# A change to a kernel

A Trainium2 kernel in raw Bass. Each change is traced through the code before it is run; then its result is given, and at the end why.

## The inputs

From the reference program:

~~~python
kernel_name = 'mk_prb_d1_jaxref_r8_58ccf2'
_drawn_inputs = setup_inputs
def setup_inputs(seed: int=0):
    np.random.seed(seed)
    _w = jnp.asarray
    def _L0_attn_setup():
        import jax, jax.numpy as jnp
        import numpy as np
        B, S, D = (2, 256, 256)
        N_HEADS, N_KV_HEADS = (16, 4)
        HEAD_DIM = D // N_HEADS
        def _apply_rope(xh, positions):
            Dh = xh.shape[-1]
            half = Dh // 2
            freqs = 1.0 / 10000.0 ** (jnp.arange(half, dtype=jnp.float32) / half)
            angles = positions[:, None].astype(jnp.float32) * freqs[None, :]
            cos, sin = (jnp.cos(angles), jnp.sin(angles))
            xp = xh.reshape(*xh.shape[:-1], half, 2)
            x0, x1 = (xp[..., 0], xp[..., 1])
            r0 = x0 * cos - x1 * sin
            r1 = x0 * sin + x1 * cos
            return jnp.stack([r0, r1], axis=-1).reshape(xh.shape)
        key = jax.random.key(seed)
        ks = jax.random.split(key, 5)
        x = jax.random.normal(ks[0], (B, S, D), dtype=jnp.float32)
        W_q = jax.random.normal(ks[1], (D, D), dtype=jnp.float32) * 0.02
        W_k = jax.random.normal(ks[2], (D, N_KV_HEADS * HEAD_DIM), dtype=jnp.float32) * 0.02
        W_v = jax.random.normal(ks[3], (D, N_KV_HEADS * HEAD_DIM), dtype=jnp.float32) * 0.02
        W_o = jax.random.normal(ks[4], (D, D), dtype=jnp.float32) * 0.02
        return {'x': x, 'W_q': W_q, 'W_k': W_k, 'W_v': W_v, 'W_o': W_o}
    _L0_attn_in = _L0_attn_setup()
    def _L0_ffn_setup():
        import jax, jax.numpy as jnp
        import numpy as np
        NUM_EXPERTS = 8
        TOP_K = 2
        HIDDEN = 256
        INTER = 256
        SWIGLU_LIMIT = 7.0
        BATCH, SEQ = (4, 256)
        key = jax.random.key(seed)
        k0, k1, k2, k3, k4 = jax.random.split(key, 5)
        x = jax.random.normal(k0, (BATCH, SEQ, HIDDEN), jnp.float32)
        Wr = jax.random.normal(k1, (HIDDEN, NUM_EXPERTS), jnp.float32) * 0.02
        Wg = jax.random.normal(k2, (NUM_EXPERTS, HIDDEN, INTER), jnp.float32) * 0.02
        Wu = jax.random.normal(k3, (NUM_EXPERTS, HIDDEN, INTER), jnp.float32) * 0.02
        Wd = jax.random.normal(k4, (NUM_EXPERTS, INTER, HIDDEN), jnp.float32) * 0.02
        return {'hidden_states': x, 'Wr': Wr, 'Wg': Wg, 'Wu': Wu, 'Wd': Wd}
    _L0_ffn_in = _L0_ffn_setup()
    _d = {'L0_attn_x': _L0_attn_in['x'], 'L0_attn_W_q': _L0_attn_in['W_q'], 'L0_attn_W_k': _L0_attn_in['W_k'], 'L0_attn_W_v': _L0_attn_in['W_v'], 'L0_attn_W_o': _L0_attn_in['W_o'], 'L0_ffn_Wr': _L0_ffn_in['Wr'], 'L0_ffn_Wg': _L0_ffn_in['Wg'], 'L0_ffn_Wu': _L0_ffn_in['Wu'], 'L0_ffn_Wd': _L0_ffn_in['Wd']}
    _x0 = _d['L0_attn_x']
    _d['L0_attn_x'] = jax.random.normal(jax.random.fold_in(jax.random.key(seed), 1), (2, 1024, 256), dtype=_x0.dtype)
    del _x0
    return _d
def setup_inputs(seed=0):
    import zlib
    import numpy as np
    out = dict(_drawn_inputs(seed))
    spreads = {}
    factors = {'L0_attn_W_q': 8.0,
     'L0_attn_W_k': 8.0,
     'L0_attn_W_v': 8.0,
     'L0_attn_W_o': 8.0,
     'L0_ffn_Wr': 5.458,
     'L0_ffn_Wg': 4.736,
     'L0_ffn_Wu': 4.683,
     'L0_ffn_Wd': 4.686}
    for name, (base, spread) in spreads.items():
        noise = np.random.default_rng([zlib.crc32(name.encode()), seed]).standard_normal(out[name].shape)
        drawn = base * np.exp(spread * noise) if base else spread * noise
        out[name] = jnp.asarray(drawn.astype(out[name].dtype))
    for name, factor in factors.items():
        out[name] = (out[name] * factor).astype(out[name].dtype)
    return out
~~~

## The kernel

This version passes the check below. Parts that the changes do not touch are left out, as marked.

~~~python
import math
from contextlib import ExitStack
import numpy as np
import concourse.bass as bass
from concourse import mybir
F32 = mybir.dt.float32
F32R = mybir.dt.float32r
I32 = mybir.dt.int32
U32 = mybir.dt.uint32
ALU = mybir.AluOpType
ACT = mybir.ActivationFunctionType
X_AXIS = mybir.AxisListType.X
P = 128
HD = 16
LN_EPS = 1e-5
CLAMP = 7.0
FAR = 3.0e38
def build(nc, x, w_q, w_k, w_v, w_o, w_r, w_g, w_u, w_d, cos_t, sin_t, out):
    B, S, D = x.shape
    C = D // P
    NH = w_q.shape[1] // HD
    KV = w_k.shape[1] // HD
    R = NH // KV
    E, _, F = w_g.shape
    NT = B * S // P
    ST_T = S // P
    G = B * KV
    HALF = S // 2
    KT = S // P
    QT = HALF // P
    TB = 4
    STACK = 4 * HD
    AUG = STACK + 2
    SLOTS = 2 * NT + E
    NA = R * QT * 2
# ... lines 36 to 39 left out
    q_hl = nc.dram_tensor("q_hl", [B, NH, 2 * HD, S], F32, kind="Internal").ap()
    k_st = nc.dram_tensor("k_st", [B, KV, STACK, S], F32, kind="Internal").ap()
    rows_in = nc.dram_tensor("rows_in", [SLOTS * P, D], F32, kind="Internal").ap()
    rows_out = nc.dram_tensor("rows_out", [SLOTS * P, D], F32, kind="Internal").ap()
    with ExitStack() as ctx:
        def sb(name, shape, dt=F32):
            return ctx.enter_context(nc.sbuf_tensor(name, shape, dt))
        def sem(name):
            return ctx.enter_context(nc.semaphore(name))
# ... lines 49 to 53 left out
                 .rearrange("p (r q) -> p r q", r=R) for i in range(2)]
        xs = sb("xs", [P, NT, D])
        xn = sb("xn", [P, NT, D])
        xn_st = [sb(f"xn_st{h}", [P, TB, D]) for h in range(2)]
        xn_t = [sb(f"xn_t{h}", [P, C, HALF]) for h in range(2)]
        wqk = sb("wqk", [P, C, (NH + KV) * HD])
        wvr = sb("wvr", [P, C, KV * HD + E])
        wo_s = sb("wo_s", [P, KV, D])
        cos_s = sb("cos_s", [P, S])
        sin_s = sb("sin_s", [P, S])
        rope_a = [sb(f"rope_a{m}", [P, HALF]) for m in range(3)]
        rope_b = [sb(f"rope_b{m}", [P, HALF]) for m in range(3)]
        rope_hi = [sb(f"rope_hi{m}", [P, HALF], F32R) for m in range(3)]
        rope_lo = [sb(f"rope_lo{m}", [P, HALF], F32R) for m in range(3)]
        stats = [sb(f"stats{h}", [P, TB, 6]) for h in range(2)]
        mean_var = [sb(f"mean_var{h}", [P, TB, 2]) for h in range(2)]
        std = [sb(f"std{h}", [P, TB]) for h in range(2)]
        rstd = [sb(f"rstd{h}", [P, TB]) for h in range(2)]
        eps = sb("eps", [P, 1])
        v_all = sb("v_all", [P, NT, KV * HD])
        ident = sb("ident", [P, P])
        earlier = sb("earlier", [P, P])
# ... lines 76 to 99 left out
        def in_spare(n, width):
            return spare[:, n * width:(n + 1) * width]
        rows = [in_spare(i, D) for i in range(2)]
# ... lines 103 to 106 left out
        y_s = [in_spare(10 + i, D) for i in range(2)]
        o_q = in_spare(6, HALF)
        o_n = in_spare(7, HALF)
        o_t = [in_spare(h, HALF) for h in range(2)]
        qa = [sb(f"qa{h}", [STACK, R, HALF], F32R) for h in range(2)]
        qb = [sb(f"qb{h}", [AUG, R, HALF], F32R) for h in range(2)]
        ka = [sb(f"ka{p}", [STACK, S], F32R) for p in range(2)]
        kb = [sb(f"kb{p}", [AUG, S], F32R) for p in range(2)]
        v_st = [sb(f"v_st{p}", [P, KT, 32]) for p in range(2)]
        mx = sb("mx", [P, R * QT, 2])
        neg_mx = sb("neg_mx", [P, R * QT])
        m_hi = [sb(f"m_hi{h}", [R * QT, P], F32R) for h in range(2)]
        m_lo = [sb(f"m_lo{h}", [R * QT, P], F32R) for h in range(2)]
# ... lines 120 to 123 left out
        bank = [ctx.enter_context(nc.psum_tensor(f"bank{i}", [P, 1024], F32)) for i in range(4)]
        def half_bank(i):
            return bank[i // 2][:, 512 * (i % 2):512 * (i % 2) + 512]
        tr_ps = [half_bank(0), half_bank(1)]
        vr_ps = half_bank(2)
        pj_ps = [half_bank(3), half_bank(4), half_bank(5)]
# ... lines 130 to 136 left out
        mx_ps = [half_bank(4), half_bank(5)]
        o_ps = half_bank(6)
        mt_ps = half_bank(7)
# ... lines 140 to 144 left out
        rows_zeroed = sem("rows_zeroed")
        pool_made = sem("pool_made")
        vec_made = sem("vec_made")
        dve_ln = sem("dve_ln")
        stats_ready = sem("stats_ready")
        std_ready = sem("std_ready")
        xn_ready = sem("xn_ready")
        xn_kept = sem("xn_kept")
        tr_ready = sem("tr_ready")
        xn_t_ready = sem("xn_t_ready")
        vr_ready = sem("vr_ready")
        vr_taken = sem("vr_taken")
        pj_ready = sem("pj_ready")
        pj_taken = sem("pj_taken")
# ... lines 159 to 161 left out
        rope_done = sem("rope_done")
        hi_ready = sem("hi_ready")
        lo_ready = sem("lo_ready")
        qk_stored = [sem(f"qk_stored{m}") for m in range(3)]
# ... lines 166 to 172 left out
        scattered = sem("scattered")
        rows_loaded = [sem(f"rows_loaded{i}") for i in range(2)]
        xt_ready = sem("xt_ready")
# ... lines 176 to 183 left out
        y_copied = sem("y_copied")
        y_stored = [sem(f"y_stored{i}") for i in range(2)]
        qa_loaded = [sem(f"qa_loaded{h}") for h in range(2)]
        qb_loaded = [sem(f"qb_loaded{h}") for h in range(2)]
        ka_loaded = [sem(f"ka_loaded{p}") for p in range(2)]
        kb_loaded = [sem(f"kb_loaded{p}") for p in range(2)]
        v_staged = sem("v_staged")
        mx_scored = sem("mx_scored")
        mx_taken = sem("mx_taken")
        neg_mx_ready = sem("neg_mx_ready")
        mt_ready = sem("mt_ready")
        m_hi_ready = sem("m_hi_ready")
        m_ready = sem("m_ready")
# ... lines 197 to 212 left out
        def _(sp):
            def load_x(b, h):
                t0 = b * ST_T + h * TB
                sp.dma_start(xs[:, t0:t0 + TB, :], xt[:, t0:t0 + TB, :]).then_inc(x_loaded[h], 16)
# ... lines 217 to 227 left out
            for b in range(B):
                for h in range(2):
                    n = 6 * b + 3 * h
                    cols = slice(h * HALF, (h + 1) * HALF)
                    for m in range(2):
                        sp.wait_ge(lo_ready, n + m + 1)
                        q_rows = q_hl[b, 8 * m:8 * m + 8, :, cols].rearrange("n (s d) q -> s n d q", s=2)
                        sp.dma_start(q_rows[0], rope_hi[m][:, :].bitcast(F32)).then_inc(qk_stored[m], 16)
                        sp.dma_start(q_rows[1], rope_lo[m][:, :].bitcast(F32)).then_inc(qk_stored[m], 16)
                    sp.wait_ge(lo_ready, n + 3)
                    for j, part in enumerate((rope_hi, rope_hi, rope_lo, rope_lo)):
                        sp.dma_start(k_st[b, :, HD * j:HD * (j + 1), cols],
                                     part[2][0:KV * HD, :].bitcast(F32)).then_inc(qk_stored[2], 16)
            def load_rows(t, i):
                sp.dma_start(rows[i][:, :], rows_in[bass.ts(t, P), :]).then_inc(rows_loaded[i], 16)
            def store_rows(t, i):
                sp.wait_ge(y_copied, t + 1)
                sp.dma_start(rows_out[bass.ts(t, P), :], y_s[i][:, :]).then_inc(y_stored[i], 16)
            sp.wait_ge(scattered, 16 * 2 * NT)
            load_rows(0, 0)
            load_rows(1, 1)
            with sp.Fori(0, SLOTS // 2 - 1) as j:
                for i in range(2):
                    sp.wait_ge(xt_ready, 2 * j + i + 1)
                    load_rows(2 * j + i + 2, i)
                    store_rows(2 * j + i, i)
            for i in range(2):
                store_rows(SLOTS - 2 + i, i)
            def load_q(dst, done, g, h):
                b, kv = g // KV, g % KV
                src = q_hl[b].rearrange("(r k) d q -> k d r q", k=KV)[kv][:, :, h * HALF:(h + 1) * HALF]
                for j in range(2):
                    sp.dma_start(dst[h][2 * HD * j:2 * HD * (j + 1), :, :].bitcast(F32), src).then_inc(done[h], 16)
            def load_k(dst, done, g, p):
                sp.dma_start(dst[p][0:STACK, :].bitcast(F32), k_st[g // KV, g % KV]).then_inc(done[p], 16)
            def load_m(h):
                for row, part in ((STACK, m_hi), (STACK + 1, m_lo)):
                    sp.dma_start(qb[h][row:row + 1, :, :].rearrange("o r (t c) -> o (r t) c", c=P).bitcast(F32),
                                 part[h][:, :].bitcast(F32)).then_inc(qb_loaded[h], 16)
# ... lines 267 to 273 left out
            for h in range(2):
                load_q(qb, qb_loaded, 0, h)
                sp.wait_ge(mx_scored, NA * (h + 1))
                load_q(qa, qa_loaded, 1, h)
                sp.wait_ge(m_ready, h + 1)
                load_m(h)
            def period(g, p, last):
                if not last:
                    sp.wait_ge(mx_scored, 2 * NA * (g + 1))
                    load_k(ka, ka_loaded, g + 2, p)
                sp.wait_ge(st_ready, 2 * KT * 2 * g + 1)
                load_k(kb, kb_loaded, g + 1, 1 - p)
                for h in range(2):
                    u = 2 * g + h
                    if not last:
                        sp.wait_ge(mx_scored, NA * (u + 3))
                        load_q(qa, qa_loaded, g + 2, h)
                    sp.wait_ge(st_ready, 2 * KT * (u + 1))
                    load_q(qb, qb_loaded, g + 1, h)
                    sp.wait_ge(m_ready, u + 3)
                    load_m(h)
# ... lines 295 to 298 left out
            def store(t, i):
                sp.wait_ge(fin_ready, t + 1)
                sp.dma_start(out_t[:, t, :], fin[i][:, :]).then_inc(stored[i], 16)
# ... lines 302 to 307 left out
        def _(pool):
            pool.memset(zeros[:, :], 0.0).then_inc(pool_made, 1)
            pool.memset(ident[:, :], 0.0).then_inc(pool_made, 1)
            pool.memset(earlier[:, :], 1.0).then_inc(pool_made, 1)
            pool.memset(ones[:, :], 1.0).then_inc(pool_made, 1)
            pool.wait_ge(pool_made, 4)
            pool.affine_select(out=ident[:, :], in_=ident[:, :], compare_op=ALU.not_equal, fill=1.0,
                               base=0, pattern=[[-1, P]], channel_multiplier=1).then_inc(pool_made, 1)
            pool.affine_select(out=earlier[:, :], in_=earlier[:, :], compare_op=ALU.is_gt, fill=0.0,
                               base=0, pattern=[[1, P]], channel_multiplier=-1).then_inc(pool_made, 1)
            pool.memset(eps[:, :], LN_EPS).then_inc(pool_made, 1)
            pool.iota(expert_no[:, :, :], pattern=[[0, 2 * NT], [1, E]], base=0, channel_multiplier=0,
                      allow_small_or_imprecise_dtypes=True).then_inc(pool_made, 1)
            pool.iota(limit[:, :, :], pattern=[[0, E], [P, NT]], base=0, channel_multiplier=0,
                      allow_small_or_imprecise_dtypes=True).then_inc(pool_made, 1)
            pool.iota(slot_no[:, :, :], pattern=[[1, SLOTS], [0, E]], base=0, channel_multiplier=0,
                      allow_small_or_imprecise_dtypes=True).then_inc(pool_made, 1)
            for p in range(2):
                pool.memset(v_st[p][:, :, HD + 1:], 0.0).then_inc(pool_made, 1)
                pool.memset(v_st[p][:, :, HD:HD + 1], 1.0).then_inc(pool_made, 1)
            pool.sem_inc(o_t_free, 2)
            pool.memset(wo_s[:, :, :], 0.0).then_inc(pool_made, 1)
            for b in range(B):
                for h in range(2):
                    k = 2 * b + h
                    pool.wait_ge(xn_ready, k + 1)
                    pool.tensor_copy(xn[:, bass.ds(b * ST_T + h * TB, TB), :], xn_st[h][:, :, :]).then_inc(xn_kept, 1)
                    for m in range(3):
                        rows_m = (P, P, KV * HD)[m]
                        pool.wait_ge(swapped, 3 * k + m + 1)
                        pool.tensor_tensor(rope_b[m][0:rows_m, :], rope_b[m][0:rows_m, :],
                                           sin_s[0:rows_m, h * HALF:(h + 1) * HALF], ALU.mult).then_inc(sin_done, 1)
            pool.wait_ge(places_ready, 1)
            pool.wait_ge(xn_kept, 2 * B)
            pool.wait_ge(rows_zeroed, 16)
            for n in range(2 * NT):
                pool.indirect_dma_start(
                    out=rows_in[:, :], out_offset=bass.IndirectOffsetOnAxis(ap=place_i[:, n:n + 1], axis=0),
                    in_=xn[:, n % NT, :], in_offset=None).then_inc(scattered, 16)
            def stage_v(g, p):
                pool.tensor_copy(v_st[p][:, :, 0:HD],
                                 v_all[:, (g // KV) * ST_T:(g // KV + 1) * ST_T, (g % KV) * HD:(g % KV + 1) * HD]).then_inc(v_staged, 1)
# ... lines 350 to 383 left out
        def _(act):
            for c in range(C):
                rows_c = slice(c * P, (c + 1) * P)
                act.dma_start(wqk[:, c, 0:NH * HD], w_q[rows_c, :]).then_inc(small_loaded, 16)
                act.dma_start(wqk[:, c, NH * HD:], w_k[rows_c, :]).then_inc(small_loaded, 16)
                act.dma_start(wvr[:, c, 0:KV * HD], w_v[rows_c, :]).then_inc(small_loaded, 16)
                act.dma_start(wvr[:, c, KV * HD:], w_r[rows_c, :]).then_inc(small_loaded, 16)
            act.dma_start(cos_s[:, :], cos_t).then_inc(small_loaded, 16)
            act.dma_start(sin_s[:, :], sin_t).then_inc(small_loaded, 16)
            act.wait_ge(pool_made, 15)
            for r in range(R):
                act.dma_start(wo_s[32 * r:32 * r + HD, :, :],
                              w_o.rearrange("(r k d) n -> r d k n", r=R, d=HD)[r]).then_inc(wo_loaded, 16)
            act.dma_start(rows_in.rearrange("(t p) d -> p t d", p=P),
                          zeros[:, :].unsqueeze(1).to_broadcast([P, SLOTS, D])).then_inc(rows_zeroed, 16)
            for b in range(B):
                for h in range(2):
                    k = 2 * b + h
                    act.wait_ge(stats_ready, k + 1)
                    act.activation(std[h][:, :], mean_var[h][:, :, 1], ACT.Sqrt, bias=eps[:, 0:1]).then_inc(std_ready, 1)
                    for c in range(C):
                        act.wait_ge(tr_ready, C * k + c + 1)
                        act.activation(xn_t[h][:, c, :], tr_ps[c], ACT.Copy).then_inc(xn_t_ready, 1)
                    for m in range(3):
                        rows_m = (P, P, KV * HD)[m]
                        act.wait_ge(pj_ready, 3 * k + m + 1)
                        act.wait_ge(lo_ready, 3 * k)
                        act.activation(rope_a[m][0:rows_m, :], pj_ps[m][0:rows_m, :], ACT.Copy).then_inc(pj_taken, 1)
                    for m in range(3):
                        rows_m = (P, P, KV * HD)[m]
                        act.wait_ge(rope_done, 3 * k + m + 1)
                        act.wait_ge(qk_stored[m], (32, 32, 64)[m] * k)
                        act.activation(rope_hi[m][0:rows_m, :], rope_a[m][0:rows_m, :], ACT.Copy).then_inc(hi_ready, 1)
            act.wait_ge(diff_ready, 1)
            act.activation(gate_t[:, 1, :], gate_t[:, 0, :], ACT.Exp).then_inc(gate_exp, 1)
            def expert(t, i, first, last):
                if not first:
                    act.wait_ge(ht_ready, t)
                    act.activation(act_t[1 - i][:, :, :].rearrange("p c n -> p (c n)"), ht_ps[1 - i][:, 0:F],
                                   ACT.Copy).then_inc(act_t_ready, 1)
                if not last:
                    act.wait_ge(xt_ready, t + 2)
                    act.activation(rows_t[1 - i][:, :, :].rearrange("p c n -> p (c n)"), xt_ps[1 - i][:, 0:D],
                                   ACT.Copy).then_inc(rows_t_ready, 1)
                act.wait_ge(gu_ready, t + 1)
                act.activation(act_g[i][:, :], gu_ps[i][:, 0:F], ACT.Silu).then_inc(silu_ready, 1)
# ... lines 430 to 465 left out
        def _(dve):
            dve.sem_inc(o_free, 1)
            for p in range(2):
                nc.vector.memset(kb[p][STACK:AUG, :].bitcast(F32), 1.0).then_inc(vec_made, 1)
            for b in range(B):
                for h in range(2):
                    k = 2 * b + h
                    t0 = b * ST_T + h * TB
                    N_LN = 3
                    dve.wait_ge(x_loaded[h], 16 * (b + 1))
                    for j in range(TB):
                        last = nc.vector.bn_stats(stats[h][:, j, :], xs[:, t0 + j, :])
                    last.then_inc(dve_ln, 1)
                    dve.wait_ge(dve_ln, N_LN * k + 1)
                    for j in range(TB):
                        last = nc.vector.bn_aggr(mean_var[h][:, j, :], stats[h][:, j, :])
                    last.then_inc(stats_ready, 1)
                    dve.wait_ge(std_ready, k + 1)
                    nc.vector.reciprocal(rstd[h][:, :], std[h][:, :]).then_inc(dve_ln, 1)
                    dve.wait_ge(dve_ln, N_LN * k + 2)
                    dve.wait_ge(stats_ready, k + 1)
                    dve.wait_ge(xn_kept, k - h)
                    dve.wait_ge(tr_ready, C * (k - h))
                    for j in range(TB):
                        last = nc.vector.tensor_scalar(xn_st[h][:, j, :], xs[:, t0 + j, :], mean_var[h][:, j, 0:1],
                                                       rstd[h][:, j:j + 1], ALU.subtract, ALU.mult)
                    last.then_inc(xn_ready, 1)
                    nc.vector.engine_nop().then_inc(dve_ln, 1)
                    dve.wait_ge(vr_ready, k + 1)
                    vr = vr_ps[:, 0:TB * (KV * HD + E)].rearrange("p (t n) -> p t n", t=TB)
                    nc.vector.tensor_copy(v_all[:, bass.ds(t0, TB), :], vr[:, :, 0:KV * HD]).then_inc(vr_taken, 1)
                    nc.vector.tensor_copy(logits[:, bass.ds(t0, TB), :], vr[:, :, KV * HD:]).then_inc(vr_taken, 1)
                    for m in range(3):
                        rows_m = (P, P, KV * HD)[m]
# ... lines 500 to 514 left out
                    for m in range(3):
# ... lines 516 to 518 left out
                        nc.vector.tensor_tensor(rope_lo[m][0:rows_m, :], rope_a[m][0:rows_m, :],
                                                rope_hi[m][0:rows_m, :].bitcast(F32), ALU.subtract).then_inc(lo_ready, 1)
            n_route = [0]
            def link(ins):
                ins.then_inc(route, 1)
                n_route[0] += 1
                dve.wait_ge(route, n_route[0])
            dve.wait_ge(vr_taken, 4 * B)
            numbers = expert_no[:, 0:NT, :]
            def pick(lg, k):
                link(nc.vector.tensor_reduce(top[:, k, :], lg[:, :, :], X_AXIS, ALU.max))
                link(nc.vector.tensor_tensor(cand[:, :, :], lg[:, :, :],
                                             top[:, k, :].unsqueeze(2).to_broadcast([P, NT, E]), ALU.is_ge))
                link(nc.vector.scalar_tensor_tensor(cand[:, :, :], cand[:, :, :], -float(E), numbers,
                                                    ALU.mult, ALU.add))
                link(nc.vector.tensor_reduce(choice[:, k, :], cand[:, :, :], X_AXIS, ALU.min))
                link(nc.vector.tensor_scalar(choice[:, k, :], choice[:, k, :], float(E), None, ALU.add))
                link(nc.vector.tensor_tensor(onehot[:, k, :, :], numbers,
                                             choice[:, k, :].unsqueeze(2).to_broadcast([P, NT, E]), ALU.is_equal))
# ... lines 538 to 581 left out
            link(nc.vector.tensor_scalar(gate_t[:, 2, :], gate_t[:, 1, :], 1.0, None, ALU.add))
            link(nc.vector.reciprocal(gate[:, 0, :], gate_t[:, 2, :]))
            nc.vector.tensor_tensor(gate[:, 1, :], gate_t[:, 1, :], gate[:, 0, :], ALU.mult).then_inc(gates_ready, 1)
            def expert(t, i):
                dve.wait_ge(silu_ready, t + 1)
                nc.vector.tensor_scalar(act_g[i][:, :], act_g[i][:, :], CLAMP, -CLAMP, ALU.min, ALU.max).then_inc(clip_done, 1)
                dve.wait_ge(clip_done, t + 1)
                nc.vector.tensor_tensor(act_h[i][:, :], gu_ps[i][:, F:2 * F], act_g[i][:, :], ALU.mult).then_inc(act_ready, 1)
            def take_y(t, i, reused):
                dve.wait_ge(y_ready, t + 1)
                if reused is not None:
                    dve.wait_ge(y_stored[i], reused)
                nc.vector.tensor_copy(y_s[i][:, :], y_ps[i][:, 0:D]).then_inc(y_copied, 1)
# ... lines 595 to 604 left out
                expert(2 * j + 1, 1)
                take_y(2 * j, 0, 16 * j)
            take_y(SLOTS - 1, 1, 16 * (SLOTS // 2 - 1))
            def maxima(v, h, n0):
                for a in range(NA):
                    dve.wait_ge(mx_scored, n0 + a + 1)
                    nc.vector.reduce_max(mx[:, a // 2, a % 2:a % 2 + 1], mx_ps[a % 2], axis=X_AXIS).then_inc(mx_taken, 1)
                dve.wait_ge(mx_taken, n0 + NA)
                nc.vector.tensor_reduce(neg_mx[:, :], mx[:, :, :], X_AXIS, ALU.max, negate=True).then_inc(neg_mx_ready, 1)
            def split_maxima(v, h, loaded):
                dve.wait_ge(mt_ready, v + 1)
                if loaded is not None:
                    dve.wait_ge(qb_loaded[h], loaded)
                nc.vector.tensor_copy(m_hi[h][:, :], mt_ps[0:R * QT, 0:P]).then_inc(m_hi_ready, 1)
                dve.wait_ge(m_hi_ready, v + 1)
                nc.vector.tensor_tensor(m_lo[h][:, :], mt_ps[0:R * QT, 0:P], m_hi[h][:, :].bitcast(F32),
                                        ALU.subtract).then_inc(m_ready, 1)
            def normalise(u, h):
                dve.wait_ge(products_done, KT * (u + 1))
                nc.vector.transpose(o_q[:, :], o_ps).then_inc(o_free, 1)
                dve.wait_ge(o_free, u + 2)
                o_b = o_q[:, :].rearrange("p (n d) -> p n d", d=32)
                n_b = o_n[:, :].rearrange("p (n d) -> p n d", d=32)
                nc.vector.reciprocal(rden[:, :], o_b[:, :, HD]).then_inc(norm, 1)
                dve.wait_ge(norm, 2 * u + 1)
                nc.vector.tensor_tensor(n_b[:, :, :], o_b[:, :, :],
                                        rden[:, :].unsqueeze(2).to_broadcast([P, HALF // 32, 32]), ALU.mult).then_inc(norm, 1)
                dve.wait_ge(norm, 2 * u + 2)
                dve.wait_ge(o_t_free, u + 1)
                nc.vector.transpose(o_t[h], o_n[:, :]).then_inc(attn_ready, 1)
            for h in range(2):
                maxima(h, h, NA * h)
                split_maxima(h, h, None)
            with dve.Fori(0, G - 1) as g:
                for h in range(2):
                    u = 2 * g + h
# ... lines 641 to 656 left out
        @block.tensor
        def _(pe):
            mm = nc.tensor.matmul
            pe.wait_ge(pool_made, 15)
            pe.wait_ge(small_loaded, 16 * (4 * C + 2))
            for b in range(B):
                for h in range(2):
                    k = 2 * b + h
                    pe.wait_ge(xn_ready, k + 1)
                    for c in range(C):
                        pe.wait_ge(xn_t_ready, C * k)
                        for j in range(TB):
                            last = nc.tensor.transpose(tr_ps[c][:, j * P:(j + 1) * P],
                                                       xn_st[h][:, j, c * P:(c + 1) * P], ident[:, :])
                        last.then_inc(tr_ready, 1)
                    pe.wait_ge(xn_t_ready, C * (k + 1))
                    pe.wait_ge(vr_taken, 2 * k)
                    NV = KV * HD + E
                    for j in range(TB):
                        for c in range(C):
                            last = mm(vr_ps[:, j * NV:(j + 1) * NV], xn_t[h][:, c, j * P:(j + 1) * P], wvr[:, c, :],
                                      start=(c == 0), stop=(c == C - 1))
                    last.then_inc(vr_ready, 1)
                    for m in range(3):
                        rows_m = (P, P, KV * HD)[m]
                        pe.wait_ge(pj_taken, 3 * k)
                        for c in range(C):
                            last = mm(pj_ps[m][0:rows_m, :], wqk[:, c, m * P:m * P + rows_m], xn_t[h][:, c, :],
                                      start=(c == 0), stop=(c == C - 1))
                        last.then_inc(pj_ready, 1)
            pe.wait_ge(choices_ready, 1)
            hot = onehot[:, :, :, :].rearrange("p k t e -> p (k t e)")
            mm(rank_ps[:, 0:2 * NT * E], earlier[:, :], hot, start=True, stop=True)
            mm(total_ps[:, 0:2 * NT * E], ones[:, :], hot, start=True, stop=True).then_inc(counts_ready, 1)
            def to_columns(t, i):
                for c in range(C):
                    last = nc.tensor.transpose(xt_ps[i][:, c * P:(c + 1) * P], rows[i][:, c * P:(c + 1) * P], ident[:, :])
                last.then_inc(xt_ready, 1)
            def gate_up(t, i):
                e = pe.value_load(slot_ei[0:1, bass.ds(t, 1)], min_val=0, max_val=E - 1)
# ... lines 697 to 713 left out
            def expert(t, i, first, last, old=True):
                gate_up(t, i)
                if not first:
                    act_columns(t - 1, 1 - i)
                if not last:
                    pe.wait_ge(rows_loaded[1 - i], 16 * ((t + 1) // 2 + 1) if isinstance(t, int) else old)
                    to_columns(t + 1, 1 - i)
                if not first:
                    down(t - 1, 1 - i, not isinstance(t, int) or t >= 3)
# ... lines 723 to 736 left out
            down(SLOTS - 1, 1, True)
            def score_max(h, p, a, n0):
                r, qt, kh = a // (2 * QT), a // 2 % QT, a % 2
                pe.wait_ge(mx_taken, n0 + a - 1)
                mm(mx_ps[a % 2], qa[h][:, r, qt * P:(qt + 1) * P], ka[p][:, kh * HALF:(kh + 1) * HALF],
                   start=True, stop=True).then_inc(mx_scored, 1)
            def turn_maxima(v):
                pe.wait_ge(neg_mx_ready, v + 1)
                nc.tensor.transpose(mt_ps[0:R * QT, 0:P], neg_mx[:, :], ident[:, :]).then_inc(mt_ready, 1)
            def scores(h, p, kt, s):
                for j in range(2):
                    if s is not None:
                        pe.wait_ge(exp_done, 2 * (s - 1) + j + 1)
                    for r in (2 * j, 2 * j + 1):
                        last = mm(st_ps[j][:, (r - 2 * j) * HALF:(r - 2 * j + 1) * HALF],
                                  kb[p][:, kt * P:(kt + 1) * P], qb[h][:, r, :], start=True, stop=True)
                    last.then_inc(st_ready, 1)
            def values(p, kt, s, u):
# ... lines 755 to 759 left out
                              start=(kt == 0), stop=(kt == KT - 1))
                last.then_inc(products_done, 1)
            pe.wait_ge(y_copied, SLOTS)
            pe.wait_ge(ka_loaded[0], 16)
            for h in range(2):
                pe.wait_ge(qa_loaded[h], 32)
                for a in range(NA):
                    r, qt, kh = a // (2 * QT), a // 2 % QT, a % 2
                    if NA * h + a >= 2:
                        pe.wait_ge(mx_taken, NA * h + a - 1)
                    mm(mx_ps[a % 2], qa[h][:, r, qt * P:(qt + 1) * P], ka[0][:, kh * HALF:(kh + 1) * HALF],
                       start=True, stop=True).then_inc(mx_scored, 1)
                turn_maxima(h)
            pe.wait_ge(vec_made, 2)
            pe.wait_ge(kb_loaded[0], 16)
            pe.wait_ge(qb_loaded[0], 64)
            scores(0, 0, 0, None)
            def group(g, p, last):
# ... lines 778 to 830 left out
NAMES = ["L0_attn_x", "L0_attn_W_q", "L0_attn_W_k", "L0_attn_W_v", "L0_attn_W_o",
         "L0_ffn_Wr", "L0_ffn_Wg", "L0_ffn_Wu", "L0_ffn_Wd"]
def kernel(**inputs):
# ... lines 834 to 839 left out
    args = [nc.dram_tensor(n, a.shape, F32, kind="ExternalInput").ap() for n, a in arrays.items()]
    out = nc.dram_tensor("out", arrays["in_L0_attn_x"].shape, F32, kind="ExternalOutput").ap()
# ... lines 842 to 845 left out
~~~

## The check

Each version is built for the chip and then run in the instruction-level simulator with its race detector on. The run must end, and the outputs must be finite and agree with the reference within bounds. A version can fail by a data race, a semaphore race, a deadlock, NaN or inf, wrong values, a read of memory that it has not written, or a refusal by the build. The simulator fills memory that was never written with NaN and refuses most reads of bytes that still belong to an earlier tile. The race detector takes semaphore waits and drains, with what follows from them, as order. Queue order serves between TensorE's matmuls and transposes, except in the row-tile case below; on another engine it does not order a compute instruction's write after an earlier compute instruction's read, whatever the distance. It also counts as data races, when nothing orders them, two engines on one PSUM bank and 32-partition quadrant, reads included; two matmuls from different row tiles of one tiling mode into one bank and quadrant; and two Pool instructions in which different Q7 cores both read or both write the same 16 partitions, the cores being counted from each operand's start partition. A wait on an engine's compute instruction covers its earlier compute instructions. Most reads of SBUF or PSUM bytes last written under another tensor's name are refused, padding included.

## Change 1, to the kernel above

~~~diff
--- before.py
+++ after.py
@@ -54,7 +54,6 @@
                  .rearrange("p (r q) -> p r q", r=R) for i in range(2)]
         xs = sb("xs", [P, NT, D])
         xn = sb("xn", [P, NT, D])
-        xn_st = [sb(f"xn_st{h}", [P, TB, D]) for h in range(2)]
         xn_t = [sb(f"xn_t{h}", [P, C, HALF]) for h in range(2)]
         wqk = sb("wqk", [P, C, (NH + KV) * HD])
         wvr = sb("wvr", [P, C, KV * HD + E])
@@ -108,10 +107,10 @@
         o_q = in_spare(6, HALF)
         o_n = in_spare(7, HALF)
         o_t = [in_spare(h, HALF) for h in range(2)]
-        qa = [sb(f"qa{h}", [STACK, R, HALF], F32R) for h in range(2)]
-        qb = [sb(f"qb{h}", [AUG, R, HALF], F32R) for h in range(2)]
-        ka = [sb(f"ka{p}", [STACK, S], F32R) for p in range(2)]
-        kb = [sb(f"kb{p}", [AUG, S], F32R) for p in range(2)]
+        qa = [sb(f"qa{h}", [P, R, HALF], F32R) for h in range(2)]
+        qb = [sb(f"qb{h}", [P, R, HALF], F32R) for h in range(2)]
+        ka = [sb(f"ka{p}", [P, S], F32R) for p in range(2)]
+        kb = [sb(f"kb{p}", [P, S], F32R) for p in range(2)]
         v_st = [sb(f"v_st{p}", [P, KT, 32]) for p in range(2)]
         mx = sb("mx", [P, R * QT, 2])
         neg_mx = sb("neg_mx", [P, R * QT])
@@ -145,11 +144,11 @@
         rows_zeroed = sem("rows_zeroed")
         pool_made = sem("pool_made")
         vec_made = sem("vec_made")
+        stacks_padded = sem("stacks_padded")
         dve_ln = sem("dve_ln")
         stats_ready = sem("stats_ready")
         std_ready = sem("std_ready")
         xn_ready = sem("xn_ready")
-        xn_kept = sem("xn_kept")
         tr_ready = sem("tr_ready")
         xn_t_ready = sem("xn_t_ready")
         vr_ready = sem("vr_ready")
@@ -238,21 +237,6 @@
                     for j, part in enumerate((rope_hi, rope_hi, rope_lo, rope_lo)):
                         sp.dma_start(k_st[b, :, HD * j:HD * (j + 1), cols],
                                      part[2][0:KV * HD, :].bitcast(F32)).then_inc(qk_stored[2], 16)
-            def load_rows(t, i):
-                sp.dma_start(rows[i][:, :], rows_in[bass.ts(t, P), :]).then_inc(rows_loaded[i], 16)
-            def store_rows(t, i):
-                sp.wait_ge(y_copied, t + 1)
-                sp.dma_start(rows_out[bass.ts(t, P), :], y_s[i][:, :]).then_inc(y_stored[i], 16)
-            sp.wait_ge(scattered, 16 * 2 * NT)
-            load_rows(0, 0)
-            load_rows(1, 1)
-            with sp.Fori(0, SLOTS // 2 - 1) as j:
-                for i in range(2):
-                    sp.wait_ge(xt_ready, 2 * j + i + 1)
-                    load_rows(2 * j + i + 2, i)
-                    store_rows(2 * j + i, i)
-            for i in range(2):
-                store_rows(SLOTS - 2 + i, i)
             def load_q(dst, done, g, h):
                 b, kv = g // KV, g % KV
                 src = q_hl[b].rearrange("(r k) d q -> k d r q", k=KV)[kv][:, :, h * HALF:(h + 1) * HALF]
@@ -277,6 +261,21 @@
                 load_q(qa, qa_loaded, 1, h)
                 sp.wait_ge(m_ready, h + 1)
                 load_m(h)
+            def load_rows(t, i):
+                sp.dma_start(rows[i][:, :], rows_in[bass.ts(t, P), :]).then_inc(rows_loaded[i], 16)
+            def store_rows(t, i):
+                sp.wait_ge(y_copied, t + 1)
+                sp.dma_start(rows_out[bass.ts(t, P), :], y_s[i][:, :]).then_inc(y_stored[i], 16)
+            sp.wait_ge(scattered, 16 * 2 * NT)
+            load_rows(0, 0)
+            load_rows(1, 1)
+            with sp.Fori(0, SLOTS // 2 - 1) as j:
+                for i in range(2):
+                    sp.wait_ge(xt_ready, 2 * j + i + 1)
+                    load_rows(2 * j + i + 2, i)
+                    store_rows(2 * j + i, i)
+            for i in range(2):
+                store_rows(SLOTS - 2 + i, i)
             def period(g, p, last):
                 if not last:
                     sp.wait_ge(mx_scored, 2 * NA * (g + 1))
@@ -310,7 +309,8 @@
             pool.memset(ident[:, :], 0.0).then_inc(pool_made, 1)
             pool.memset(earlier[:, :], 1.0).then_inc(pool_made, 1)
             pool.memset(ones[:, :], 1.0).then_inc(pool_made, 1)
-            pool.wait_ge(pool_made, 4)
+            pool.memset(wo_s[:, :, :], 0.0).then_inc(pool_made, 1)
+            pool.wait_ge(pool_made, 5)
             pool.affine_select(out=ident[:, :], in_=ident[:, :], compare_op=ALU.not_equal, fill=1.0,
                                base=0, pattern=[[-1, P]], channel_multiplier=1).then_inc(pool_made, 1)
             pool.affine_select(out=earlier[:, :], in_=earlier[:, :], compare_op=ALU.is_gt, fill=0.0,
@@ -325,20 +325,20 @@
             for p in range(2):
                 pool.memset(v_st[p][:, :, HD + 1:], 0.0).then_inc(pool_made, 1)
                 pool.memset(v_st[p][:, :, HD:HD + 1], 1.0).then_inc(pool_made, 1)
+            pool.wait_ge(pool_made, 15)
+            for n, q in enumerate(qa + qb):
+                pool.memset(q[STACK:P, :, :].bitcast(F32), 0.0).then_inc(stacks_padded, 1)
+                pool.wait_ge(stacks_padded, n + 1)
             pool.sem_inc(o_t_free, 2)
-            pool.memset(wo_s[:, :, :], 0.0).then_inc(pool_made, 1)
             for b in range(B):
                 for h in range(2):
                     k = 2 * b + h
-                    pool.wait_ge(xn_ready, k + 1)
-                    pool.tensor_copy(xn[:, bass.ds(b * ST_T + h * TB, TB), :], xn_st[h][:, :, :]).then_inc(xn_kept, 1)
                     for m in range(3):
                         rows_m = (P, P, KV * HD)[m]
                         pool.wait_ge(swapped, 3 * k + m + 1)
                         pool.tensor_tensor(rope_b[m][0:rows_m, :], rope_b[m][0:rows_m, :],
                                            sin_s[0:rows_m, h * HALF:(h + 1) * HALF], ALU.mult).then_inc(sin_done, 1)
             pool.wait_ge(places_ready, 1)
-            pool.wait_ge(xn_kept, 2 * B)
             pool.wait_ge(rows_zeroed, 16)
             for n in range(2 * NT):
                 pool.indirect_dma_start(
@@ -390,30 +390,36 @@
                 act.dma_start(wvr[:, c, KV * HD:], w_r[rows_c, :]).then_inc(small_loaded, 16)
             act.dma_start(cos_s[:, :], cos_t).then_inc(small_loaded, 16)
             act.dma_start(sin_s[:, :], sin_t).then_inc(small_loaded, 16)
-            act.wait_ge(pool_made, 15)
+            act.wait_ge(pool_made, 8)
             for r in range(R):
                 act.dma_start(wo_s[32 * r:32 * r + HD, :, :],
                               w_o.rearrange("(r k d) n -> r d k n", r=R, d=HD)[r]).then_inc(wo_loaded, 16)
             act.dma_start(rows_in.rearrange("(t p) d -> p t d", p=P),
                           zeros[:, :].unsqueeze(1).to_broadcast([P, SLOTS, D])).then_inc(rows_zeroed, 16)
-            for b in range(B):
-                for h in range(2):
-                    k = 2 * b + h
-                    act.wait_ge(stats_ready, k + 1)
-                    act.activation(std[h][:, :], mean_var[h][:, :, 1], ACT.Sqrt, bias=eps[:, 0:1]).then_inc(std_ready, 1)
-                    for c in range(C):
-                        act.wait_ge(tr_ready, C * k + c + 1)
-                        act.activation(xn_t[h][:, c, :], tr_ps[c], ACT.Copy).then_inc(xn_t_ready, 1)
-                    for m in range(3):
-                        rows_m = (P, P, KV * HD)[m]
-                        act.wait_ge(pj_ready, 3 * k + m + 1)
-                        act.wait_ge(lo_ready, 3 * k)
-                        act.activation(rope_a[m][0:rows_m, :], pj_ps[m][0:rows_m, :], ACT.Copy).then_inc(pj_taken, 1)
-                    for m in range(3):
-                        rows_m = (P, P, KV * HD)[m]
-                        act.wait_ge(rope_done, 3 * k + m + 1)
-                        act.wait_ge(qk_stored[m], (32, 32, 64)[m] * k)
-                        act.activation(rope_hi[m][0:rows_m, :], rope_a[m][0:rows_m, :], ACT.Copy).then_inc(hi_ready, 1)
+            def copy_columns(k):
+                for c in range(C):
+                    act.wait_ge(tr_ready, C * k + c + 1)
+                    if k >= 2:
+                        act.wait_ge(pj_ready, 3 * (k - 1))
+                    act.activation(xn_t[k % 2][:, c, :], tr_ps[c], ACT.Copy).then_inc(xn_t_ready, 1)
+            for k in range(2 * B):
+                act.wait_ge(stats_ready, k + 1)
+                act.activation(std[k % 2][:, :], mean_var[k % 2][:, :, 1], ACT.Sqrt, bias=eps[:, 0:1]).then_inc(std_ready, 1)
+                if k == 1:
+                    copy_columns(0)
+            for k in range(2 * B):
+                if k < 2 * B - 1:
+                    copy_columns(k + 1)
+                for m in range(3):
+                    rows_m = (P, P, KV * HD)[m]
+                    act.wait_ge(pj_ready, 3 * k + m + 1)
+                    act.wait_ge(lo_ready, 3 * (k - 1) + m + 1 if k else 0)
+                    act.activation(rope_a[m][0:rows_m, :], pj_ps[m][0:rows_m, :], ACT.Copy).then_inc(pj_taken, 1)
+                for m in range(3):
+                    rows_m = (P, P, KV * HD)[m]
+                    act.wait_ge(rope_done, 3 * k + m + 1)
+                    act.wait_ge(qk_stored[m], (32, 32, 64)[m] * k)
+                    act.activation(rope_hi[m][0:rows_m, :], rope_a[m][0:rows_m, :], ACT.Copy).then_inc(hi_ready, 1)
             act.wait_ge(diff_ready, 1)
             act.activation(gate_t[:, 1, :], gate_t[:, 0, :], ACT.Exp).then_inc(gate_exp, 1)
             def expert(t, i, first, last):
@@ -466,12 +472,16 @@
         def _(dve):
             dve.sem_inc(o_free, 1)
             for p in range(2):
+                nc.vector.memset(kb[p][STACK:P, :].bitcast(F32), 0.0).then_inc(vec_made, 1)
+                nc.vector.memset(ka[p][STACK:P, :].bitcast(F32), 0.0).then_inc(vec_made, 1)
+            dve.wait_ge(vec_made, 4)
+            for p in range(2):
                 nc.vector.memset(kb[p][STACK:AUG, :].bitcast(F32), 1.0).then_inc(vec_made, 1)
             for b in range(B):
                 for h in range(2):
                     k = 2 * b + h
                     t0 = b * ST_T + h * TB
-                    N_LN = 3
+                    N_LN = 2
                     dve.wait_ge(x_loaded[h], 16 * (b + 1))
                     for j in range(TB):
                         last = nc.vector.bn_stats(stats[h][:, j, :], xs[:, t0 + j, :])
@@ -484,13 +494,14 @@
                     nc.vector.reciprocal(rstd[h][:, :], std[h][:, :]).then_inc(dve_ln, 1)
                     dve.wait_ge(dve_ln, N_LN * k + 2)
                     dve.wait_ge(stats_ready, k + 1)
-                    dve.wait_ge(xn_kept, k - h)
-                    dve.wait_ge(tr_ready, C * (k - h))
                     for j in range(TB):
-                        last = nc.vector.tensor_scalar(xn_st[h][:, j, :], xs[:, t0 + j, :], mean_var[h][:, j, 0:1],
+                        last = nc.vector.tensor_scalar(xn[:, t0 + j, :], xs[:, t0 + j, :], mean_var[h][:, j, 0:1],
                                                        rstd[h][:, j:j + 1], ALU.subtract, ALU.mult)
                     last.then_inc(xn_ready, 1)
-                    nc.vector.engine_nop().then_inc(dve_ln, 1)
+            for b in range(B):
+                for h in range(2):
+                    k = 2 * b + h
+                    t0 = b * ST_T + h * TB
                     dve.wait_ge(vr_ready, k + 1)
                     vr = vr_ps[:, 0:TB * (KV * HD + E)].rearrange("p (t n) -> p t n", t=TB)
                     nc.vector.tensor_copy(v_all[:, bass.ds(t0, TB), :], vr[:, :, 0:KV * HD]).then_inc(vr_taken, 1)
@@ -523,6 +534,7 @@
                 ins.then_inc(route, 1)
                 n_route[0] += 1
                 dve.wait_ge(route, n_route[0])
+            dve.wait_ge(pool_made, 11)
             dve.wait_ge(vr_taken, 4 * B)
             numbers = expert_no[:, 0:NT, :]
             def pick(lg, k):
@@ -582,6 +594,23 @@
             link(nc.vector.tensor_scalar(gate_t[:, 2, :], gate_t[:, 1, :], 1.0, None, ALU.add))
             link(nc.vector.reciprocal(gate[:, 0, :], gate_t[:, 2, :]))
             nc.vector.tensor_tensor(gate[:, 1, :], gate_t[:, 1, :], gate[:, 0, :], ALU.mult).then_inc(gates_ready, 1)
+            def maxima(v, h, n0):
+                for a in range(NA):
+                    dve.wait_ge(mx_scored, n0 + a + 1)
+                    nc.vector.reduce_max(mx[:, a // 2, a % 2:a % 2 + 1], mx_ps[a % 2], axis=X_AXIS).then_inc(mx_taken, 1)
+                dve.wait_ge(mx_taken, n0 + NA)
+                nc.vector.tensor_reduce(neg_mx[:, :], mx[:, :, :], X_AXIS, ALU.max, negate=True).then_inc(neg_mx_ready, 1)
+            def split_maxima(v, h, loaded):
+                dve.wait_ge(mt_ready, v + 1)
+                if loaded is not None:
+                    dve.wait_ge(qb_loaded[h], loaded)
+                nc.vector.tensor_copy(m_hi[h][:, :], mt_ps[0:R * QT, 0:P]).then_inc(m_hi_ready, 1)
+                dve.wait_ge(m_hi_ready, v + 1)
+                nc.vector.tensor_tensor(m_lo[h][:, :], mt_ps[0:R * QT, 0:P], m_hi[h][:, :].bitcast(F32),
+                                        ALU.subtract).then_inc(m_ready, 1)
+            for h in range(2):
+                maxima(h, h, NA * h)
+                split_maxima(h, h, None)
             def expert(t, i):
                 dve.wait_ge(silu_ready, t + 1)
                 nc.vector.tensor_scalar(act_g[i][:, :], act_g[i][:, :], CLAMP, -CLAMP, ALU.min, ALU.max).then_inc(clip_done, 1)
@@ -605,20 +634,6 @@
                 expert(2 * j + 1, 1)
                 take_y(2 * j, 0, 16 * j)
             take_y(SLOTS - 1, 1, 16 * (SLOTS // 2 - 1))
-            def maxima(v, h, n0):
-                for a in range(NA):
-                    dve.wait_ge(mx_scored, n0 + a + 1)
-                    nc.vector.reduce_max(mx[:, a // 2, a % 2:a % 2 + 1], mx_ps[a % 2], axis=X_AXIS).then_inc(mx_taken, 1)
-                dve.wait_ge(mx_taken, n0 + NA)
-                nc.vector.tensor_reduce(neg_mx[:, :], mx[:, :, :], X_AXIS, ALU.max, negate=True).then_inc(neg_mx_ready, 1)
-            def split_maxima(v, h, loaded):
-                dve.wait_ge(mt_ready, v + 1)
-                if loaded is not None:
-                    dve.wait_ge(qb_loaded[h], loaded)
-                nc.vector.tensor_copy(m_hi[h][:, :], mt_ps[0:R * QT, 0:P]).then_inc(m_hi_ready, 1)
-                dve.wait_ge(m_hi_ready, v + 1)
-                nc.vector.tensor_tensor(m_lo[h][:, :], mt_ps[0:R * QT, 0:P], m_hi[h][:, :].bitcast(F32),
-                                        ALU.subtract).then_inc(m_ready, 1)
             def normalise(u, h):
                 dve.wait_ge(products_done, KT * (u + 1))
                 nc.vector.transpose(o_q[:, :], o_ps).then_inc(o_free, 1)
@@ -632,9 +647,6 @@
                 dve.wait_ge(norm, 2 * u + 2)
                 dve.wait_ge(o_t_free, u + 1)
                 nc.vector.transpose(o_t[h], o_n[:, :]).then_inc(attn_ready, 1)
-            for h in range(2):
-                maxima(h, h, NA * h)
-                split_maxima(h, h, None)
             with dve.Fori(0, G - 1) as g:
                 for h in range(2):
                     u = 2 * g + h
@@ -657,37 +669,56 @@
         @block.tensor
         def _(pe):
             mm = nc.tensor.matmul
-            pe.wait_ge(pool_made, 15)
+            pe.wait_ge(pool_made, 7)
+            def columns(k):
+                pe.wait_ge(xn_ready, k + 1)
+                for c in range(C):
+                    if k:
+                        pe.wait_ge(xn_t_ready, C * (k - 1) + c + 1)
+                    for j in range(TB):
+                        last = nc.tensor.transpose(tr_ps[c][:, j * P:(j + 1) * P],
+                                                   xn[:, k * TB + j, c * P:(c + 1) * P], ident[:, :])
+                    last.then_inc(tr_ready, 1)
+            NV = KV * HD + E
+            columns(0)
             pe.wait_ge(small_loaded, 16 * (4 * C + 2))
-            for b in range(B):
-                for h in range(2):
-                    k = 2 * b + h
-                    pe.wait_ge(xn_ready, k + 1)
+            for k in range(2 * B):
+                h = k % 2
+                if k < 2 * B - 1:
+                    columns(k + 1)
+                pe.wait_ge(xn_t_ready, C * (k + 1))
+                pe.wait_ge(vr_taken, 2 * k)
+                for j in range(TB):
                     for c in range(C):
-                        pe.wait_ge(xn_t_ready, C * k)
-                        for j in range(TB):
-                            last = nc.tensor.transpose(tr_ps[c][:, j * P:(j + 1) * P],
-                                                       xn_st[h][:, j, c * P:(c + 1) * P], ident[:, :])
-                        last.then_inc(tr_ready, 1)
-                    pe.wait_ge(xn_t_ready, C * (k + 1))
-                    pe.wait_ge(vr_taken, 2 * k)
-                    NV = KV * HD + E
-                    for j in range(TB):
-                        for c in range(C):
-                            last = mm(vr_ps[:, j * NV:(j + 1) * NV], xn_t[h][:, c, j * P:(j + 1) * P], wvr[:, c, :],
-                                      start=(c == 0), stop=(c == C - 1))
-                    last.then_inc(vr_ready, 1)
-                    for m in range(3):
-                        rows_m = (P, P, KV * HD)[m]
-                        pe.wait_ge(pj_taken, 3 * k)
-                        for c in range(C):
-                            last = mm(pj_ps[m][0:rows_m, :], wqk[:, c, m * P:m * P + rows_m], xn_t[h][:, c, :],
-                                      start=(c == 0), stop=(c == C - 1))
-                        last.then_inc(pj_ready, 1)
+                        last = mm(vr_ps[:, j * NV:(j + 1) * NV], xn_t[h][:, c, j * P:(j + 1) * P], wvr[:, c, :],
+                                  start=(c == 0), stop=(c == C - 1))
+                last.then_inc(vr_ready, 1)
+                for m in range(3):
+                    rows_m = (P, P, KV * HD)[m]
+                    pe.wait_ge(pj_taken, 3 * (k - 1) + m + 1 if k else 0)
+                    for c in range(C):
+                        last = mm(pj_ps[m][0:rows_m, :], wqk[:, c, m * P:m * P + rows_m], xn_t[h][:, c, :],
+                                  start=(c == 0), stop=(c == C - 1))
+                    last.then_inc(pj_ready, 1)
             pe.wait_ge(choices_ready, 1)
             hot = onehot[:, :, :, :].rearrange("p k t e -> p (k t e)")
             mm(rank_ps[:, 0:2 * NT * E], earlier[:, :], hot, start=True, stop=True)
             mm(total_ps[:, 0:2 * NT * E], ones[:, :], hot, start=True, stop=True).then_inc(counts_ready, 1)
+            def turn_maxima(v):
+                pe.wait_ge(neg_mx_ready, v + 1)
+                nc.tensor.transpose(mt_ps[0:R * QT, 0:P], neg_mx[:, :], ident[:, :]).then_inc(mt_ready, 1)
+            pe.wait_ge(vec_made, 6)
+            pe.wait_ge(stacks_padded, 4)
+            pe.wait_ge(ka_loaded[0], 16)
+            for h in range(2):
+                pe.wait_ge(qa_loaded[h], 32)
+                for a in range(NA):
+                    r, qt, kh = a // (2 * QT), a // 2 % QT, a % 2
+                    if NA * h + a >= 2:
+                        pe.wait_ge(mx_taken, NA * h + a - 1)
+                    mm(mx_ps[a % 2], qa[h][:, r, qt * P:(qt + 1) * P], ka[0][:, kh * HALF:(kh + 1) * HALF],
+                       start=True, stop=True).then_inc(mx_scored, 1)
+                turn_maxima(h)
             def to_columns(t, i):
                 for c in range(C):
                     last = nc.tensor.transpose(xt_ps[i][:, c * P:(c + 1) * P], rows[i][:, c * P:(c + 1) * P], ident[:, :])
@@ -740,9 +771,6 @@
                 pe.wait_ge(mx_taken, n0 + a - 1)
                 mm(mx_ps[a % 2], qa[h][:, r, qt * P:(qt + 1) * P], ka[p][:, kh * HALF:(kh + 1) * HALF],
                    start=True, stop=True).then_inc(mx_scored, 1)
-            def turn_maxima(v):
-                pe.wait_ge(neg_mx_ready, v + 1)
-                nc.tensor.transpose(mt_ps[0:R * QT, 0:P], neg_mx[:, :], ident[:, :]).then_inc(mt_ready, 1)
             def scores(h, p, kt, s):
                 for j in range(2):
                     if s is not None:
@@ -760,17 +788,6 @@
                               start=(kt == 0), stop=(kt == KT - 1))
                 last.then_inc(products_done, 1)
             pe.wait_ge(y_copied, SLOTS)
-            pe.wait_ge(ka_loaded[0], 16)
-            for h in range(2):
-                pe.wait_ge(qa_loaded[h], 32)
-                for a in range(NA):
-                    r, qt, kh = a // (2 * QT), a // 2 % QT, a % 2
-                    if NA * h + a >= 2:
-                        pe.wait_ge(mx_taken, NA * h + a - 1)
-                    mm(mx_ps[a % 2], qa[h][:, r, qt * P:(qt + 1) * P], ka[0][:, kh * HALF:(kh + 1) * HALF],
-                       start=True, stop=True).then_inc(mx_scored, 1)
-                turn_maxima(h)
-            pe.wait_ge(vec_made, 2)
             pe.wait_ge(kb_loaded[0], 16)
             pe.wait_ge(qb_loaded[0], 64)
             scores(0, 0, 0, None)
~~~

### Trace

**Step 1. Hunks in order.** Constants: C=2, NT=16, TB=4, B=2, KV=4, R=4, QT=4, KT=8, E=8, SLOTS=40, NA=32, STACK=64, AUG=66.
- `xn_st` goes; LayerNorm writes `xn` directly.
- `qa`, `qb`, `ka`, `kb` grow to 128 partitions.
- `stacks_padded` is new and `xn_kept` goes.
- SP: the expert row loop moves behind the first maxima loads.
- Pool: the `wo_s` memset moves up, pads are written on `qa`/`qb`, and the copy to `xn` goes.
- ACT: waits `pool_made` 8; the loop is skewed by `copy_columns`.
- DVE: pads on `ka`/`kb`; LN is split from rope; N_LN=2; the nop goes; `pool_made` 11 is waited; maxima for group 0 move ahead of the experts.
- PE: `pool_made` 7, `columns(k)` one ahead, early maxima on banks 4, 5, 7.

**Step 2. `pool_made` counts.** The order is zeros 1, ident 2, earlier 3, ones 4, wo_s 5, two selects 6 and 7, eps 8, iotas 9 to 11, v_st 12 to 15. PE at 7 has ident, earlier and ones. ACT at 8 has eps, zeros and wo_s, which are all it needs. DVE at 11 has the three iotas before `numbers` is read. The v_st constants (12 to 15) lie before `pool.wait_ge(pool_made, 15)`, and PE waits `stacks_padded` 4 behind that. All counts fit.

**Step 3. Pool pads.** `q[STACK:P]` starts at partition 64, so core 0 serves 64 to 79, which core 4 serves in full-width memsets. Do they conflict? Pool waits `pool_made` 15 before, and `stacks_padded` n+1 after each of four. The next Pool compute, on `rope_b`, follows the wait for 4. Ordered. The Trainium skill's GPSIMD page asks for such a semaphore wait where a Pool instruction reads partitions that a different core wrote in the preceding one; for two writes the rule is the check's.

**Step 4. Are all 128 operand rows written?** `ka`, `kb` rows 64 to 127: DVE zeros, `vec_made` 1 to 4. Then `dve.wait_ge(vec_made, 4)` and ones on `kb` rows 64 and 65, 5 and 6. `qa`, `qb` rows 64 to 127: Pool zeros. PE waits `vec_made` 6 and `stacks_padded` 4 before the first maximum. Rows 0 to 63 come by DMA and do not overlap the pads. `load_m` rewrites `qb` rows 64 and 65: it waits `m_ready`, from DVE behind `mt_ready`, from PE behind `stacks_padded` 4. Ordered. Zero times zero adds nothing to the scores; the maxima ignore rows past 64 and the scores see ones against m_hi and m_lo as before. SBUF bytes per partition do not change for these; `xn_st` frees 8 KiB.

**Step 5. LN loop without the nop.** At k=2, `mean_var[0]` and `rstd[0]` are rewritten; the k=0 `tensor_scalar` read them. Is that write ordered? The wait is `dve_ln` 2k+1 = 5, whose fifth increment comes from the k=2 `bn_stats`, issued after that `tensor_scalar`, and the wait covers earlier DVE work. `stats[0]` is rewritten before that wait, but its reader `bn_aggr` k=0 is covered by `stats_ready` 1. `std[0]` at k=2: ACT waits `stats_ready` 3, later than `reciprocal` k=0. Closed.

**Step 6. ACT and PE skew, deadlock.** ACT: Sqrt 0, Sqrt 1, copy 0, Sqrt 2, Sqrt 3. Copy 0 needs `tr_ready` 1 and 2, from `columns(0)`, which needs `xn_ready` 1 only. DVE finishes k=0..3 on the four roots.
Then ACT k=0 takes copy 1; PE k=0 gives `columns(1)` after `xn_t_ready` 1 and 2, then vr and pj 1 to 3. ACT takes pj, rope follows. ACT k=1: copy 2 needs `pj_ready` 3, already met, and `tr_ready` 5, 6 from PE k=1, whose `columns(2)` needs `xn_t_ready` 3, 4 from copy 1. PE k=1 pj waits `pj_taken` 1, 2, 3. ACT k=2: copy 3 needs `pj_ready` 6. PE k=3 has no columns left and ACT k=3 no copy. No cycle.

**Step 7. Overwrites in the skew.** `xn_t[0]` at k=2 waits `pj_ready` 3, so all k=0 readers, vr included, are done. `tr_ps[c]` waits the copy of the same c. `rope_a[m]` waits `lo_ready` 3(k-1)+m+1, the last printed reader of that m; ACT's own hi read is ahead of it because lo reads `rope_hi`. `vr_ps` waits `vr_taken` 2k. `pj_ps[m]` waits ACT's copy; formerly `xn_ready` also put DVE's previous rope ahead. If DVE read `pj_ps` in the partly left-out rope lines this would matter; the printed copy to `rope_a` is its only printed reader. Left there.

**Step 8. `xn` readers.** Tile `k * TB + j` equals t0 + j since t0 = 4k. The scatter waits `places_ready`, which comes at the end of the routing chain; its increment is left out, but DVE's route writes the places, and those follow all LN writes. No one rewrites `xn` in printed lines before SP's wait for `scattered`.

**Step 9. Early maxima on PSUM.** `mx_ps` is half banks 4 and 5, last held by `pj_ps[1]` and `[2]`. PE has passed `choices_ready`, behind DVE's rope and so behind ACT's copies. Could DVE still be reading `rank_ps` or `total_ps` when the first two maxima are written? Nothing waits on that read, so it turns on their banks, which are left out; only 4 or 5 would collide. Bank 7 is safe: `turn_maxima` waits `neg_mx_ready`, issued by DVE after routing. Unresolved, but banks 6 and 7, or 0 and 1, would be clean.

**Step 10. Expert banks after the maxima.** `to_columns(0)` needs `rows_loaded`; SP issues that load after `m_ready` 2, so DVE has finished with `mx_ps` and `mt_ps`. Ordered. `scores` still waits `y_copied` SLOTS.

**Step 11. Deadlock in the new order.** SP waits `mx_scored` 32, `m_ready` 1, 64, 2, then `scattered`. PE's maxima need SP's loads, issued before those waits, and DVE's `mx_taken`. DVE reaches maxima after `gates_ready`, needing `pool_made` 11, `counts_ready` and `gate_exp` on the way. Pool scatters independently. Then experts run on all engines in the same order. `qa_loaded` reaches 64 only after `mx_scored` of that half, past PE's wait for 32. No loop, no premature count. `mx` rewritten by the second maxima is behind `mt_ready` 1, hence behind the reduce.

**Step 12. Weighing.** No printed line fails. The riskiest new access is the early write of banks 4 and 5; against earlier `pj` readers `pe.wait_ge(choices_ready, 1)` closes it, and against later expert use SP's `m_ready` wait does. The remainder is the banks of `rank_ps`/`total_ps` and the rope lines; a fault there would be a data race. The forecast is a pass.

Verdict before the run: it passes the check (chance of passing: 79 in 100).

### Result

The version passed the check.

## Why change 1 passed

A near version failed with a data race:

~~~text
RaceCondition: Serialization hazard (Pool instruction with Q7 core 4 writing SBUF partitions 64-79 then Pool instruction with Q7 core 0 writing SBUF partitions 64-79): the earlier instruction is Pool instruction #19 and engine Pool is only synchronized with Pool instructions through #8 when the current instruction issues; two Q7 cores both reading, or both writing, the same 16 SBUF partitions at the same time can corrupt data and hang the Pool engine (seen on trn2 hardware). Make the Pool engine wait for the earlier instruction's completion before it issues the current one.
Earlier instruction:
[cut]
~~~

From that version to this one:

~~~diff
--- before.py
+++ after.py
@@ -310,5 +310,6 @@
             pool.memset(earlier[:, :], 1.0).then_inc(pool_made, 1)
             pool.memset(ones[:, :], 1.0).then_inc(pool_made, 1)
-            pool.wait_ge(pool_made, 4)
+            pool.memset(wo_s[:, :, :], 0.0).then_inc(pool_made, 1)
+            pool.wait_ge(pool_made, 5)
             pool.affine_select(out=ident[:, :], in_=ident[:, :], compare_op=ALU.not_equal, fill=1.0,
                                base=0, pattern=[[-1, P]], channel_multiplier=1).then_inc(pool_made, 1)
@@ -325,9 +326,9 @@
                 pool.memset(v_st[p][:, :, HD + 1:], 0.0).then_inc(pool_made, 1)
                 pool.memset(v_st[p][:, :, HD:HD + 1], 1.0).then_inc(pool_made, 1)
+            pool.wait_ge(pool_made, 15)
             for n, q in enumerate(qa + qb):
                 pool.memset(q[STACK:P, :, :].bitcast(F32), 0.0).then_inc(stacks_padded, 1)
                 pool.wait_ge(stacks_padded, n + 1)
             pool.sem_inc(o_t_free, 2)
-            pool.memset(wo_s[:, :, :], 0.0).then_inc(pool_made, 1)
             for b in range(B):
                 for h in range(2):
@@ -390,5 +391,5 @@
             act.dma_start(cos_s[:, :], cos_t).then_inc(small_loaded, 16)
             act.dma_start(sin_s[:, :], sin_t).then_inc(small_loaded, 16)
-            act.wait_ge(pool_made, 15)
+            act.wait_ge(pool_made, 8)
             for r in range(R):
                 act.dma_start(wo_s[32 * r:32 * r + HD, :, :],
@@ -534,4 +535,5 @@
                 n_route[0] += 1
                 dve.wait_ge(route, n_route[0])
+            dve.wait_ge(pool_made, 11)
             dve.wait_ge(vr_taken, 4 * B)
             numbers = expert_no[:, 0:NT, :]
@@ -668,6 +670,5 @@
         def _(pe):
             mm = nc.tensor.matmul
-            pe.wait_ge(pool_made, 15)
-            pe.wait_ge(small_loaded, 16 * (4 * C + 2))
+            pe.wait_ge(pool_made, 7)
             def columns(k):
                 pe.wait_ge(xn_ready, k + 1)
@@ -681,4 +682,5 @@
             NV = KV * HD + E
             columns(0)
+            pe.wait_ge(small_loaded, 16 * (4 * C + 2))
             for k in range(2 * B):
                 h = k % 2
~~~

The riskiest place is the new Pool memset on `q[STACK:P, :, :]`. It starts at partition 64, so Q7 core 0 writes partitions 64-79, which core 4 writes in a full-width memset. `pool.wait_ge(pool_made, 15)` keeps it right: all fifteen Pool instructions that raise `pool_made`, the `v_st` memsets and the moved `wo_s` memset included, are complete before the first pad. `pool.wait_ge(stacks_padded, n + 1)` then closes each pad against the next Pool compute.

The near version has no such wait before the pads; its last printed Pool wait is `pool.wait_ge(pool_made, 4)`. Its message names core 4 writing partitions 64-79, then core 0 writing the same, with Pool known complete only through #8 while the earlier writer is #19. That earlier writer is likely a `v_st` memset, the last full-width writes ahead of the pads; the message is cut before naming it.

There `wo_s` was the fifteenth increment and stood behind the pads, so a wait for 15 before them could not have been met. The memset now stands ahead of the selects, so the wait for 15 can be met, and the wait for 4 becomes 5. The rule comes from the message and the check; the GPSIMD page supports the remedy, a semaphore wait between Pool instructions.

The trace in hindsight. The forecast was right. Step 3 decided it: it named cores 0 and 4 on partitions 64 to 79 and closed them with the wait for 15. The counts 5, 7, 8, 11 and 15 in step 2 recount correctly.

The phrase "on the four roots" in step 6 holds, since DVE waits `std_ready` 1 to 4. 

Steps 7, 8 and 9 rested on left-out lines: the rope reads, the increment of `places_ready`, and the banks of `rank_ps` and `total_ps`. The run reports no race there, which settles those doubts for the checker only; behaviour on a chip is not run.

To carry over. When a Pool memset is added whose operand starts at a partition other than that of its neighbours, count the Q7 cores from each start and check for a semaphore wait or an explicit drain covering every earlier Pool instruction in which a different core writes the same 16 partitions, and, for a wait, that all increments it counts are issued before it.
